# Vision transformer tower with patch embedding, attention and grouped expert feed-forward layers

A Trainium2 kernel in raw Bass, and a series of changes to it. Each change is traced through the code, then its result is given.

The kernel embeds image patches, runs attention, and then evaluates four groups of eight experts in 32 steps per group, four hidden chunks to an expert. SP loads weights into `w_stage`; ACT and the pool split them into fp16 high and low parts in four rotating slots of `w_hi` and `w_lo`. In each step the PE's `up` fills `bank[c]`, ACT applies the ReLU, ACT, DVE or pool form `h_hi` and `h_lo`, and `down` accumulates the expert output in bank 4 or 5. The DVE gates each output, the pool sums all but the last two of the final group, and `y_out` normalises a finished group during the next one, the final group after the loop. Counting semaphores such as `w_hi_ready`, `up_done`, `relu_done`, `split_done` and `down_done` order the engines; group 0 is unrolled and the other three run in a hardware loop.

## The inputs

The reference program's inputs, by name, type and shape:

~~~text
x: float32 [8, 1, 128, 128]
L0_tok_W1_w: float32 [128, 256]
L0_tok_W1_b: float32 [128]
L0_tok_W1_sw: float32 [128, 256]
L0_tok_W1_sb: float32 [128]
L0_tok_W2_w: float32 [128, 256]
L0_tok_W2_b: float32 [128]
L0_tok_W2_sw: float32 [128, 256]
L0_tok_W2_sb: float32 [128]
L0_tok_W3_w: float32 [128, 128]
L0_tok_W3_b: float32 [128]
L0_tok_eps_in1: float32 [256]
L0_tok_eps_out1: float32 [128]
L0_tok_eps_in2: float32 [256]
L0_tok_eps_out2: float32 [128]
L0_attn_Wqkv: float32 [384, 128]
L0_attn_bqkv: float32 [384]
L0_attn_Wproj: float32 [128, 128]
L0_attn_bproj: float32 [128]
L0_ffn_ln_g: float32 [128]
L0_ffn_ln_b: float32 [128]
L0_ffn_wg_group: float32 [128, 4]
L0_ffn_wg_inner: float32 [4, 128, 8]
L0_ffn_W1: float32 [4, 8, 128, 512]
L0_ffn_b1: float32 [4, 8, 512]
L0_ffn_W2: float32 [4, 8, 512, 128]
L0_ffn_b2: float32 [4, 8, 128]
L0_ffn_gln_g: float32 [4, 128]
L0_ffn_gln_b: float32 [4, 128]
~~~

## The kernel

This version passes the check below. Parts that the changes do not touch are left out, as marked.

~~~python
from contextlib import ExitStack
import numpy as np
import concourse.bass as bass
from concourse import mybir
F32 = mybir.dt.float32
F16 = mybir.dt.float16
ALU = mybir.AluOpType
ACT = mybir.ActivationFunctionType
AX = mybir.AxisListType
P = 128
IMG, PIX, PATCH = 8, 128, 16
SIDE = PIX // PATCH
L = SIDE * SIDE
N = IMG * L
NC = N // P
FEAT = PATCH * PATCH
KF = FEAT // P
D = 128
HEADS = 8
HD = D // HEADS
G, E, H = 4, 8, 512
HC = H // P
SETS = G + 1
EPS = 1e-5
TINY = 2.0 ** -60
B2_AT, W_AT = HC, 8
WCOLS = W_AT + 2 * H
WSPLIT = 4
AHEAD = 2
STEPS = E * HC
LAG = 6
OUT_LAG = 2
RING = 8
ACT_HIGH = (0, 2)
BACK_STEP = 11
Y_ROOT_STEP = 18
MASKS, DVE_MASKS = HEADS // 2, 3
UNITS = 2 * HEADS // MASKS
EARLY = 5
GATES_STEP = 8
SEED_STEP = 12
LOGITS_STEP = 1
GAP_STEP = 3
WARM = (11, 15, 17, 3, 15, 6)
PT_BANK = [6, 7, 0, 1]
ATTN_BANK, SUM_BANK = [2, 4], [3, 5]
PROJ_BANK = [6, 0, 7, 1]
H0_BANK = [4, 5, 0, 1]
def columns(parts):
    at, where = 0, {}
    for name, width in parts:
        where[name] = slice(at, at + width)
        at += width
    return where, at
TOK_PARTS = [("noise_in", KF * 2), ("noise_out", 2), ("noise_row", 2 * D), ("b", 2), ("sb", 2), ("w", KF * 2 * D),
             ("sw", KF * 2 * D)]
MID_PARTS = [("w3T", D), ("b3", D), ("pe", D), ("ident", D), ("wqkvT", 6 * D), ("bqkv", 4), ("bv_cols", P),
             ("cos", L), ("sin", L), ("headmask", HEADS // 2), ("parmask", D), ("wprojT", D), ("bproj", D)]
FFN_PARTS = [("wg", G), ("wgi", G * E), ("ln_g", 1), ("ln_b", 1), ("order", E), ("gln_g", G * D), ("gln_b", D)]
TOK_AT, TOK_W = columns(TOK_PARTS)
MID_AT, MID_W = columns(MID_PARTS)
FFN_AT, FFN_W = columns(FFN_PARTS)
def vit_tower(nc, tok_in, x_in, mid_in, ffn_in, experts, out):
    ctx = ExitStack()
    with ctx:
        def sb(name, shape, dt=F32):
            return ctx.enter_context(nc.sbuf_tensor(name, shape, dt))
        def sem(name):
            return ctx.enter_context(nc.semaphore(name))
        bank = [ctx.enter_context(nc.psum_tensor(f"bank{i}", [P, 512], F32)) for i in range(8)]
        gates_dram = nc.dram_tensor("gates_t", [G * E, N], F32)
        tok = sb("tok", [P, TOK_W])
        patches = sb("patches", [P, KF, N])
        mid = sb("mid", [P, MID_W])
        ffn = sb("ffn", [P, FFN_W])
        def tk(name):
            return tok[:, TOK_AT[name]]
        def md(name):
            return mid[:, MID_AT[name]]
        def ff(name):
            return ffn[:, FFN_AT[name]]
        NOISE = KF * 2 + 2 + 2 * D
        noise_abs = sb("noise_abs", [P, NOISE])
        noise_log = sb("noise_log", [P, NOISE])
        noise_f = sb("noise_f", [P, NOISE])
        w_noise = sb("w_noise", [P, KF * 2 * D])
        w_noisy = sb("w_noisy", [P, KF * 2 * D])
        b_noisy = sb("b_noisy", [P, 2])
        gate_in = sb("gate_in", [P, N])
        gate_cap = sb("gate_cap", [P, N])
        gate_u = sb("gate_u", [P, N])
        gate_n = sb("gate_n", [P, N])
        gate_in_inner = sb("gate_in_inner", [P, N])
        ln_bias = sb("ln_bias", [P, 2])
        warm = sb("warm", [P, N], F16)
        gate_r = sb("gate_r", [P, N])
        gated = sb("gated", [P, N])
        pe_b3 = sb("pe_b3", [P, D])
        h0 = sb("h0", [P, NC, D])
        h0_bproj = sb("h0_bproj", [P, NC, D])
        stats = sb("stats", [P, NC, 6])
        mv = sb("mv", [P, NC, 2])
        small = sb("small", [P, 8, NC])
        xhat = sb("xhat", [P, NC, D])
        xhatT = sb("xhatT", [P, N])
# ... lines 106 to 136 left out
        w_stage = sb("w_stage", [P, E, WCOLS])
        minus_b1 = sb("minus_b1", [P, E, HC])
        w_hi = sb("w_hi", [P, WSPLIT, 2 * H], F16)
        w_lo = sb("w_lo", [P, WSPLIT, 2 * H], F16)
        relu = probs_both[:].rearrange("p t c n -> p (t c) n")
        h_hi = shifted[:].rearrange("p c n -> p (c n)").bitcast(F16).rearrange("p (t c n) -> p t c n", t=2, c=HC)
        h_lo = h_lo_store[:].rearrange("p c n -> p (c n)").bitcast(F16).rearrange("p (t c n) -> p t c n", t=2, c=HC)
        o_gated = sb("o_gated", [P, 2, N])
        moe_accT = sb("moe_accT", [P, N])
# ... lines 146 to 152 left out
        tok_landed, mid_landed, ffn_landed = sem("tok_landed"), sem("mid_landed"), sem("ffn_landed")
        w_landed = [sem(f"w_landed{i}") for i in range(E)]
        iw_landed = [sem(f"iw_landed{i}") for i in range(E)]
        gates_stored, out_stored = sem("gates_stored"), sem("out_stored")
# ... lines 157 to 185 left out
        act_hi_done = sem("act_hi_done")
        hi_done, split_done, down_done = sem("hi_done"), sem("split_done"), sem("down_done")
        o_gated_ready, o_summed = sem("o_gated_ready"), sem("o_summed")
        yT_mm, y_var_ready, y_root_ready, yT_read = sem("yT_mm"), sem("y_var_ready"), sem("y_root_ready"), sem("yT_read")
# ... lines 190 to 192 left out
        def half_cols(half):
            return slice(half * N // 2, (half + 1) * N // 2)
        block = ctx.enter_context(nc.Block())
        def wide(ap, shape):
            return ap.to_broadcast(shape)
        def reuse(eng, signal, count):
            if not isinstance(count, int) or count > 0:
                eng.wait_ge(signal, count)
        def from_psum(g, s):
            return s % HC in ACT_HIGH and not (isinstance(g, int) and s < EARLY)
        def high_made(eng, g, s):
            e, c = divmod(s, HC)
            others = [x for x in range(HC) if x not in ACT_HIGH]
            if c in ACT_HIGH:
                eng.wait_ge(act_hi_done, g * (E * len(ACT_HIGH)) + (e * len(ACT_HIGH) + ACT_HIGH.index(c) + 1))
            else:
                eng.wait_ge(hi_done, g * (E * len(others)) + (e * len(others) + others.index(c) + 1))
        @block.sync
        def _(sync):
# ... lines 212 to 216 left out
            sync.dma_start(mid[:], mid_in).then_inc(mid_landed, 16)
            sync.dma_start(w_stage[:, 0, :], experts[0]).then_inc(w_landed[0], 16)
            sync.dma_start(ffn[:], ffn_in).then_inc(ffn_landed, 16)
            for e in range(1, E):
                sync.dma_start(w_stage[:, e, :], experts[e]).then_inc(w_landed[e], 16)
            sync.wait_ge(gatesT_ready, 1)
            sync.dma_start(gates_dram[:, :], gatesT[0:G * E, :]).then_inc(gates_stored, 16)
# ... lines 224 to 226 left out
            with sync.Fori(1, G) as g:
                for e in range(E):
# ... lines 229 to 231 left out
                    sync.sem_inc(held, 1)
                    sync.dma_start(w_stage[:, e, :], experts[bass.ds(expert, 1), :, :].squeeze(0)).then_inc(w_landed[e], 16)
                    sync.dma_start(iw_rows[:, e, :], gates_dram[bass.ds(expert, 1), :].to_broadcast([P, N])).then_inc(iw_landed[e], 16)
            for e in range(AHEAD):
                sync.wait_ge(w_lo_ready, (G - 1) * E + e + 1)
                sync.wait_ge(relu_done, (G - 1) * STEPS + HC * (e + 1))
                sync.dma_start(w_stage[:, e, 0:HC], experts[e, :, 0:HC]).then_inc(w_landed[e], 16)
            for half in range(2):
                sync.wait_ge(out_ready, 2 * half + 2)
# ... lines 241 to 243 left out
        def _(pe):
            def keep_warm(n, spare):
                for _ in range(n):
                    nc.tensor.matmul(bank[spare][:], warm[:, 0:P], warm[:], start=True, stop=True)
# ... lines 248 to 328 left out
            def gate_logits():
                pe.wait_ge(wgi_lo_ready, 1)
                for c in range(NC):
                    cols = slice(c * P, (c + 1) * P)
                    dst = bank[6][:, 128 + c * G * E:128 + (c + 1) * G * E]
                    nc.tensor.matmul(dst, z_hi[:, cols], wgi_hi[:], start=True, stop=False)
                    nc.tensor.matmul(dst, z_lo[:, cols], wgi_hi[:], start=False, stop=False)
                    nc.tensor.matmul(dst, z_hi[:, cols], wgi_lo[:], start=False, stop=True)
                pe.wait_ge(zhatT_ready, 2)
                for c in range(NC):
                    mm = nc.tensor.matmul(bank[6][:, c * G:(c + 1) * G], zhatT[:, c * P:(c + 1) * P], ff("wg"), start=True, stop=True)
                mm.then_inc(logits_mm, 1)
            def up(g, s):
                e, c = divmod(s, HC)
                if c == 0:
                    pe.wait_ge(w_hi_ready, g * E + (e + 1))
                    pe.wait_ge(w_lo_ready, g * E + (e + 1))
                reuse(pe, split_done if from_psum(g, s - HC) else relu_done, g * STEPS + (s + 1 - HC))
                cols = slice(c * P, (c + 1) * P)
                nc.tensor.matmul(bank[c][:], w_hi[:, e % WSPLIT, cols], z_hi[:], start=True, stop=False)
                nc.tensor.matmul(bank[c][:], w_hi[:, e % WSPLIT, cols], z_lo[:], start=False, stop=False)
                nc.tensor.matmul(bank[c][:], w_lo[:, e % WSPLIT, cols], z_hi[:], start=False, stop=True).then_inc(up_done, 1)
            def down(g, s):
                e, c = divmod(s, HC)
                pe.wait_ge(split_done, g * STEPS + (s + 1))
                if c == 0:
                    reuse(pe, o_gated_ready, g * E + (e - 1))
                cols = slice(H + c * D, H + (c + 1) * D)
                o = bank[4 + e % 2]
                nc.tensor.matmul(o[:], w_hi[:, e % WSPLIT, cols], h_hi[:, e % 2, c, :], start=(c == 0), stop=False)
                nc.tensor.matmul(o[:], w_hi[:, e % WSPLIT, cols], h_lo[:, e % 2, c, :], start=False, stop=False)
                nc.tensor.matmul(o[:], w_lo[:, e % WSPLIT, cols], h_hi[:, e % 2, c, :], start=False, stop=(c == HC - 1)).then_inc(down_done, 1)
            def back(g):
                pe.wait_ge(o_summed, g * E)
                for c in range(NC):
                    nc.tensor.transpose(bank[6][:, c * P:(c + 1) * P], moe_sumT[:, c * P:(c + 1) * P], ident).then_inc(yT_mm, 1)
            def back_last(part):
                for c in range(NC):
                    cols = slice(c * P, (c + 1) * P)
                    if part == 0:
                        if c == 0:
                            pe.wait_ge(o_summed, G * E - 2)
                            pe.wait_ge(relu_done, G * STEPS)
                        nc.tensor.matmul(bank[c][:, 0:P], moe_accT[:, cols], ident, start=True, stop=False)
                    if part == 1:
# ... lines 374 to 379 left out
            def gates_turn():
                pe.wait_ge(gates_ready, 1)
                for c in range(NC):
                    mm = nc.tensor.transpose(bank[7][0:SETS * E, c * P:(c + 1) * P], gates[:, c].rearrange("p s e -> p (s e)"), ident)
                mm.then_inc(gatesT_mm, 1)
            def out_bias():
                pe.wait_ge(gatesT_ready, 1)
                for c in range(NC):
                    mm = nc.tensor.matmul(bank[7][:, c * P:(c + 1) * P], gatesT[:, c * P:(c + 1) * P],
                                          ffn[0:SETS * E, FFN_AT["gln_b"]], start=True, stop=True)
                mm.then_inc(seed_out_mm, 1)
            def group(g):
                for s in range(STEPS):
                    if isinstance(g, int):
                        if s == 0:
                            pe.wait_ge(z_hi_ready, 2)
# ... lines 396 to 420 left out
        def _(act):
            chain = [0]
            def link(ins):
                chain[0] += 1
                ins.then_inc(act_chain, 1)
                act.wait_ge(act_chain, chain[0])
            def root(src, tmp, dst, ready):
                link(nc.scalar.activation(tmp, src, ACT.Ln))
                nc.scalar.activation(dst, tmp, ACT.Exp, scale=-0.5).then_inc(ready, 1)
            def split_hi(e):
                nc.scalar.activation(minus_b1[:, e, :], w_stage[:, e, 0:HC], ACT.Copy, scale=-1.0).then_inc(minus_b1_ready, 1)
                nc.scalar.activation(w_hi[:, e % WSPLIT, :], w_stage[:, e, W_AT:], ACT.Copy).then_inc(w_hi_ready, 1)
            act.preload_act_table_set("natural_log_exp_and_others")
            act.wait_ge(constants_set, 1)
# ... lines 435 to 437 left out
            def gate_exp(half):
                act.wait_ge(cap_ready, half + 1)
                nc.scalar.activation(gate_u[:, half_cols(half)], gate_cap[:, half_cols(half)], ACT.Exp).then_inc(u_ready, 1)
            def gate_copy(half):
                nc.scalar.activation(gate_in[:, half_cols(half)], bank[half][:, 0:N // 2], ACT.Identity, bias=b_noisy[:, 0:1]).then_inc(gate_copied, 1)
            def denominator(half):
                act.wait_ge(n_ready, half + 1)
                link(nc.scalar.activation(gate_cap[:, half_cols(half)], gate_n[:, half_cols(half)], ACT.Ln, bias=ln_bias[:, 1:2]))
                nc.scalar.activation(gate_r[:, half_cols(half)], gate_cap[:, half_cols(half)], ACT.Exp, scale=-1.0).then_inc(denom_inverse, 1)
            gate_exp(0)
            gate_copy(0)
            gate_exp(1)
            gate_copy(1)
            denominator(0)
            denominator(1)
            for e in range(2):
                act.wait_ge(w_landed[e], 16)
                split_hi(e)
            act.wait_ge(ffn_landed, 16)
            nc.scalar.activation(wgi_hi[:], ff("wgi"), ACT.Copy).then_inc(wgi_hi_ready, 1)
            act.wait_ge(var_ready, 1)
            root(small[:, 0, :], small[:, 1, :], small[:, 2, :], root_ready)
            for half in range(2):
                act.wait_ge(xhatT_mm, 2 * half + 2)
                nc.scalar.activation(xhatT[:, half_cols(half)], bank[6 + half][:, half_cols(half)], ACT.Copy).then_inc(xhatT_ready, 1)
            for e in range(2, WSPLIT):
                act.wait_ge(w_landed[e], 16)
                split_hi(e)
            act.wait_ge(k_ready, 1)
            for h in range(DVE_MASKS, MASKS):
                nc.scalar.activation(k_heads[:, :, h, :], qkT[:, 1, :].rearrange("p (b l) -> p b l", b=IMG), ACT.Copy,
                                     scale=mid[:, MID_AT["headmask"].start + h:MID_AT["headmask"].start + h + 1]).then_inc(k_heads_act, 1)
            for i in range(2):
                act.wait_ge(v_mm, i + 1)
                nc.scalar.activation(v_heads[:, 4 * i:4 * i + 4, :], bank[i][:].rearrange("p (b d) -> p b d", b=4), ACT.Copy).then_inc(v_ready, 1)
            def turned_out(c):
                act.wait_ge(probsT_mm, c + 1)
                nc.scalar.activation(probsT[:, c, :], bank[PT_BANK[c]][:], ACT.Copy).then_inc(probsT_ready, 1)
            def inverse_sums(half):
                cols = slice(half * N // 2, (half + 1) * N // 2)
                act.wait_ge(sums_mm, 2 * half + 2)
                link(nc.scalar.activation(sum_log[:, cols], bank[SUM_BANK[half]][:, cols], ACT.Ln))
                nc.scalar.activation(sum_inv[:, cols], sum_log[:, cols], ACT.Exp, scale=-1.0).then_inc(sums_inverse, 1)
            for c in range(NC):
                act.wait_ge(shifted_ready, c + 1)
                nc.scalar.activation(probs[:, c, :], shifted[:, c, :], ACT.Exp, scale=float(HD) ** -0.5).then_inc(probs_ready, 1)
                if c >= 1:
                    turned_out(c - 1)
            turned_out(NC - 1)
            inverse_sums(0)
            inverse_sums(1)
            act.wait_ge(var_ready, 3)
            root(small[:, 0:2, :], small[:, 2:4, :], small[:, 4:6, :], root_ready)
            for half in range(2):
                act.wait_ge(zT_ready, half + 1)
                nc.scalar.activation(z_hi[:, half_cols(half)], zT[:, half_cols(half)], ACT.Copy).then_inc(z_hi_ready, 1)
            for half in range(2):
                nc.scalar.activation(zhatT[:, half_cols(half)], bank[4 + half][:, half_cols(half)], ACT.Copy).then_inc(zhatT_ready, 1)
            def y_root(g):
                act.wait_ge(y_var_ready, g)
                if isinstance(g, int):
                    act.wait_ge(y_var_ready, g)
                nc.scalar.activation(y_small[:, 1, :], y_small[:, 0, :], ACT.Ln).then_inc(y_root_ready, 1)
                act.wait_ge(y_root_ready, 2 * g - 1)
                nc.scalar.activation(y_small[:, 2, :], y_small[:, 1, :], ACT.Exp, scale=-0.5).then_inc(y_root_ready, 1)
            def group(g):
                for s in range(STEPS):
                    e, c = divmod(s, HC)
                    if isinstance(g, int) and s == GATES_STEP + 1:
                        act.wait_ge(gatesT_mm, 1)
                        nc.scalar.activation(gatesT[:], bank[7][0:SETS * E, :], ACT.Copy).then_inc(gatesT_ready, 1)
                    act.wait_ge(up_done, g * STEPS + (s + 1))
                    reuse(act, split_done, g * STEPS + (s + 1 - RING))
                    high_done = act_hi_done if c in ACT_HIGH else hi_done
                    b1 = w_stage[:, e, c:c + 1]
                    if from_psum(g, s):
                        reuse(act, down_done, g * STEPS + (s + 1 - 2 * HC))
                        nc.scalar.activation(h_hi[:, e % 2, c, :], bank[c][:], ACT.Relu, bias=b1).then_inc(high_done, 1)
                        high_made(act, g, s)
                        act.wait_ge(minus_b1_ready, g * E + (e + 1))
                        nc.scalar.activation(relu[:, s % RING, :], h_hi[:, e % 2, c, :], ACT.Identity, bias=minus_b1[:, e, c:c + 1]).then_inc(relu_done, 1)
                    else:
                        nc.scalar.activation(relu[:, s % RING, :], bank[c][:], ACT.Relu, bias=b1).then_inc(relu_done, 1)
                        if isinstance(g, int) and s < EARLY:
                            act.wait_ge(relu_done, g * STEPS + (s + 1))
                            nc.scalar.activation(h_hi[:, e % 2, c, :], relu[:, s % RING, :], ACT.Copy).then_inc(high_done, 1)
                    if c == 2 and (not isinstance(g, int) or e + AHEAD >= WSPLIT):
                        n = e + AHEAD
                        act.wait_ge(w_landed[n % E], g * 16 + 16 * (1 + n // E))
                        reuse(act, down_done, g * STEPS + HC * (n - WSPLIT + 1))
                        split_hi(n % E)
                    if isinstance(g, int) and s == GAP_STEP:
                        act.wait_ge(gap_ready, 1)
                        nc.scalar.activation(top[:, 5, :], top[:, 4, :], ACT.Exp).then_inc(gap_exp, 1)
                    if s == Y_ROOT_STEP and not isinstance(g, int):
                        y_root(g)
            group(0)
            with act.Fori(1, G) as g:
                group(g)
            y_root(G)
        @block.gpsimd
        def _(pool):
            def split_lo(e):
                nc.gpsimd.tensor_tensor(w_lo[:, e % WSPLIT, :], w_stage[:, e, W_AT:], w_hi[:, e % WSPLIT, :], ALU.subtract).then_inc(w_lo_ready, 1)
            nc.gpsimd.memset(warm[:], 1.0).then_inc(pool_chain, 1)
            nc.gpsimd.memset(ln_bias[:, 0:1], TINY).then_inc(pool_chain, 1)
            nc.gpsimd.memset(ln_bias[:, 1:2], 2.0).then_inc(pool_chain, 1)
            pool.wait_ge(pool_chain, 3)
            pool.sem_inc(constants_set, 1)
            for half in range(2):
                cols = half_cols(half)
                pool.wait_ge(m_ready, half + 1)
                nc.gpsimd.tensor_tensor(gate_in_inner[:, cols], gate_in_inner[:, cols], gate_n[:, cols], ALU.mult).then_inc(mn_ready, 1)
            for e in range(2):
                pool.wait_ge(w_hi_ready, e + 1)
                split_lo(e)
            pool.wait_ge(wgi_hi_ready, 1)
            nc.gpsimd.tensor_tensor(wgi_lo[:], ff("wgi"), wgi_hi[:], ALU.subtract).then_inc(wgi_lo_ready, 1)
            pool.wait_ge(mid_landed, 16)
            pool.wait_ge(h0_ready, NC)
            nc.gpsimd.tensor_tensor(h0_bproj[:], h0[:], md("bproj").unsqueeze(1).to_broadcast([P, NC, D]), ALU.add).then_inc(h0b_ready, 1)
            pool.wait_ge(rot_ready, 2)
            nc.gpsimd.tensor_tensor(qkT[:, 0, :], rot_a[:, 0, :], rot_b[:, 0, :], ALU.add).then_inc(q_ready, 1)
            for e in range(2, WSPLIT):
                pool.wait_ge(w_hi_ready, e + 1)
                split_lo(e)
            for s in range(EARLY):
                high_made(pool, 0, s)
                nc.gpsimd.tensor_tensor(h_lo[:, s // HC % 2, s % HC, :], relu[:, s % RING, :], h_hi[:, s // HC % 2, s % HC, :], ALU.subtract).then_inc(split_done, 1)
            def sum_output(g, e):
                if isinstance(g, int):
                    g, e = g + e // E, e % E
                pool.wait_ge(o_gated_ready, g * E + (e + 1))
                if not (isinstance(g, int) and g == 0 and e == 0):
                    pool.wait_ge(o_summed, g * E + e)
                pool.sem_inc(held, 1)
                nc.gpsimd.tensor_tensor(moe_sumT[:] if e % E == E - 1 else moe_accT[:], zT[:] if e % E == 0 else moe_accT[:], o_gated[:, e % 2, :], ALU.add).then_inc(o_summed, 1)
            def group(g):
                for e in range(E):
                    if not isinstance(g, int) or e + AHEAD >= WSPLIT:
                        pool.wait_ge(w_hi_ready, g * E + (e + AHEAD + 1))
                        split_lo((e + AHEAD) % E)
                    if not isinstance(g, int) or e >= OUT_LAG:
                        sum_output(g, e - OUT_LAG)
            group(0)
            with pool.Fori(1, G) as g:
                group(g)
        @block.vector
        def _(dve):
            chain = [0]
            def link(ins):
                chain[0] += 1
                ins.then_inc(dve_chain, 1)
                dve.wait_ge(dve_chain, chain[0])
            def newton(ve, y, t, out_):
                link(nc.vector.scalar_tensor_tensor(t, y, -0.5, y, ALU.mult, ALU.mult))
                link(nc.vector.tensor_tensor(t, t, ve, ALU.mult))
                link(nc.vector.scalar_tensor_tensor(out_, t, 1.5, y, ALU.add, ALU.mult))
            def variance():
                for c in range(NC):
                    ins = nc.vector.bn_aggr(mv[:, c, :], stats[:, c, :])
                link(ins)
                nc.vector.tensor_scalar(small[:, 0, :], mv[:, :, 1], EPS, None, ALU.add).then_inc(var_ready, 1)
# ... lines 601 to 629 left out
            def gate_inner(half):
                cols = half_cols(half)
                dve.wait_ge(inner_mm, half + 1)
                dve.wait_ge(gate_copied, half + 1)
                dve.wait_ge(n_ready, half + 1)
                nc.vector.scalar_tensor_tensor(gate_in_inner[:, cols], bank[2 + half][:, 0:N // 2], b_noisy[:, 1:2], gate_in[:, cols], ALU.add, ALU.mult).then_inc(m_ready, 1)
# ... lines 636 to 735 left out
            chain[0] += 2
            nc.vector.memset(logits[:, :, G, G:E], -1e30).then_inc(dve_chain, 1)
            dve.wait_ge(logits_mm, 1)
            nc.vector.tensor_tensor(logits[:, :, G, 0:G], bank[6][:, 0:NC * G].rearrange("p (c g) -> p c g", c=NC),
                                    small[:, 3, :].unsqueeze(2).to_broadcast([P, NC, G]), ALU.mult).then_inc(dve_chain, 1)
            link(nc.vector.tensor_copy(logits[:].rearrange("p c s e -> p c (s e)")[:, :, 0:G * E],
                                       bank[6][:, 128:128 + NC * G * E].rearrange("p (c x) -> p c x", c=NC)))
            link(nc.vector.tensor_reduce(top[:, 0, :], flat(logits), AX.X, ALU.max))
            link(nc.vector.tensor_tensor(flat(equal), flat(logits), spread(top[:, 0, :]), ALU.is_equal))
            link(nc.vector.tensor_tensor(flat(key), flat(equal), order, ALU.mult))
            link(nc.vector.tensor_reduce(top[:, 1, :], flat(key), AX.X, ALU.max))
            link(nc.vector.tensor_tensor(flat(first), flat(key), spread(top[:, 1, :]), ALU.is_equal))
            link(nc.vector.scalar_tensor_tensor(flat(rest), flat(first), -1e38, flat(logits), ALU.mult, ALU.add))
            link(nc.vector.tensor_reduce(top[:, 2, :], flat(rest), AX.X, ALU.max))
            nc.vector.tensor_tensor(top[:, 4, :], top[:, 2, :], top[:, 0, :], ALU.subtract).then_inc(gap_ready, 1)
            link(nc.vector.tensor_tensor(flat(equal), flat(rest), spread(top[:, 2, :]), ALU.is_equal))
            link(nc.vector.tensor_tensor(flat(key), flat(equal), order, ALU.mult))
            link(nc.vector.tensor_reduce(top[:, 3, :], flat(key), AX.X, ALU.max))
            link(nc.vector.tensor_tensor(flat(second), flat(key), spread(top[:, 3, :]), ALU.is_equal))
            dve.wait_ge(gap_exp, 1)
            link(nc.vector.tensor_scalar(top[:, 6, :], top[:, 5, :], 1.0, None, ALU.add))
            link(nc.vector.reciprocal(top[:, 7, :], top[:, 6, :]))
            link(nc.vector.tensor_tensor(top[:, 6, :], top[:, 5, :], top[:, 7, :], ALU.mult))
            link(nc.vector.tensor_tensor(flat(first), flat(first), spread(top[:, 7, :]), ALU.mult))
            link(nc.vector.tensor_tensor(flat(second), flat(second), spread(top[:, 6, :]), ALU.mult))
            nc.vector.tensor_tensor(flat(gates), flat(first), flat(second), ALU.add).then_inc(gates_ready, 1)
            def seed_out():
                dve.wait_ge(out_seeded, NC)
                dve.wait_ge(seed_out_mm, 1)
                link(nc.vector.tensor_tensor(out_acc[:], bank[7][:].rearrange("p (c d) -> p c d", c=NC), out_acc[:], ALU.add))
            def high(g, s):
                e, c = divmod(s, HC)
                dve.wait_ge(relu_done, g * STEPS + (s + 1))
                reuse(dve, down_done, g * STEPS + (s + 1 - 2 * HC))
                nc.vector.tensor_copy(h_hi[:, e % 2, c, :], relu[:, s % RING, :]).then_inc(hi_done, 1)
            def low(g, s):
                e, c = divmod(s, HC)
                high_made(dve, g, s)
                if from_psum(g, s):
                    dve.wait_ge(relu_done, g * STEPS + (s + 1))
                    dve.wait_ge(minus_b1_ready, g * E + (e + 1))
                    nc.vector.scalar_tensor_tensor(h_lo[:, e % 2, c, :], bank[c][:], minus_b1[:, e, c:c + 1], relu[:, s % RING, :],
                                                   ALU.max, ALU.subtract).then_inc(split_done, 1)
                else:
                    nc.vector.tensor_tensor(h_lo[:, e % 2, c, :], relu[:, s % RING, :], h_hi[:, e % 2, c, :], ALU.subtract).then_inc(split_done, 1)
            def gate_last():
                dve.wait_ge(down_done, G * STEPS)
                dve.wait_ge(iw_landed[E - 1], G * 16)
                dve.wait_ge(o_summed, G * E - 2)
                for c in range(NC):
                    cols = slice(c * P, (c + 1) * P)
                    nc.vector.scalar_tensor_tensor(o_gated[:, (E - 1) % 2, cols], bank[4 + (E - 1) % 2][:, cols], w_stage[:, E - 1, B2_AT:B2_AT + 1],
                                                   iw_rows[:, E - 1, cols], ALU.add, ALU.mult).then_inc(last_gated, 1)
            def gate_output(g, e):
                dve.wait_ge(down_done, g * STEPS + HC * (e + 1))
                dve.wait_ge(iw_landed[e % E], g * 16 + (16 if e >= 0 else 0))
                reuse(dve, o_summed, g * E + (e - 1))
                nc.vector.scalar_tensor_tensor(o_gated[:, e % 2, :], bank[4 + e % 2][:], w_stage[:, e % E, B2_AT:B2_AT + 1], iw_rows[:, e % E, :], ALU.add, ALU.mult).then_inc(o_gated_ready, 1)
            def y_chunk(g, c):
                return bank[c][:, 0:P] if isinstance(g, int) else bank[6][:, c * P:(c + 1) * P]
            YLINKS = 8
            Y_PARTS = 5
            Y_AT = {13: 0, 16: 1, 18: 2, 21: 3, 24: 4}
            def y_link(ins, g, n):
                ins.then_inc(yT_read, 1)
                dve.wait_ge(yT_read, g * YLINKS + (n + 1 - YLINKS))
            def y_out(g, part):
                if part == 0:
                    for c in range(NC):
                        dve.wait_ge(yT_mm, (g - 1) * NC + (c + 1) if isinstance(g, int) else g * NC)
                        ins = nc.vector.bn_stats(y_stats[:, c, :], y_chunk(g, c))
                    y_link(ins, g, 0)
                if part == 1:
                    dve.sem_inc(held, 1)
                    for c in range(NC):
                        ins = nc.vector.bn_aggr(y_mv[:, c, :], y_stats[:, c, :])
                    y_link(ins, g, 1)
                    nc.vector.tensor_scalar(y_small[:, 0, :], y_mv[:, :, 1], EPS, None, ALU.add).then_inc(y_var_ready, 1)
                if part == 2:
                    for c in range(NC):
                        if isinstance(g, int):
                            gain = ffn[:, FFN_AT["gln_g"].start + (g - 1) * D:FFN_AT["gln_g"].start + g * D]
                        else:
                            gain = ff("gln_g").rearrange("p (g d) -> p g d", g=G)[:, bass.ds(g - 1, 1), :].rearrange("p a d -> p (a d)")
                        ins = nc.vector.scalar_tensor_tensor(y_gain[:, c, :], y_chunk(g, c), y_mv[:, c, 0:1], gain, ALU.subtract, ALU.mult)
                    y_link(ins, g, 2)
                if part == 3:
                    dve.wait_ge(y_root_ready, 2 * g)
                    y = y_small[:, 2, :]
                    y_link(nc.vector.scalar_tensor_tensor(y_small[:, 3, :], y, -0.5, y, ALU.mult, ALU.mult), g, 3)
                    y_link(nc.vector.tensor_tensor(y_small[:, 3, :], y_small[:, 3, :], y_small[:, 0, :], ALU.mult), g, 4)
                    y_link(nc.vector.scalar_tensor_tensor(y_small[:, 4, :], y_small[:, 3, :], 1.5, y, ALU.add, ALU.mult), g, 5)
                    if isinstance(g, int):
                        gw = gates[:, :, G, g - 1]
                    else:
                        gw = gates[:, :, G, bass.ds(g - 1, 1)].rearrange("p c a -> p (c a)")
                    y_link(nc.vector.tensor_tensor(y_small[:, 5, :], y_small[:, 4, :], gw, ALU.mult), g, 6)
                if part == 4:
                    for c in range(NC):
                        ins = nc.vector.scalar_tensor_tensor(out_acc[:, c, :], y_gain[:, c, :], y_small[:, 5, c:c + 1], out_acc[:, c, :], ALU.mult, ALU.add)
                        if isinstance(g, int) and c < NC - 1:
                            ins.then_inc(out_ready, 1)
                    y_link(ins, g, 7)
            def group(g):
                for s in range(STEPS):
                    if isinstance(g, int) and s < EARLY:
                        continue
                    if isinstance(g, int) and s == EARLY:
                        dve.wait_ge(split_done, EARLY)
                    if s % HC not in ACT_HIGH:
                        high(g, s)
                    low(g, s)
                    if isinstance(g, int):
                        if s == SEED_STEP + 2:
                            seed_out()
                    if s % HC == 2 and (s >= 2 * HC or not isinstance(g, int)):
                        gate_output(g, s // HC - 2)
                    if not isinstance(g, int) and s in Y_AT:
                        y_out(g, Y_AT[s])
            group(0)
            with dve.Fori(1, G) as g:
                group(g)
            gate_output(G, -2)
            gate_last()
            for part in range(Y_PARTS):
                y_out(G, part)
            nc.vector.engine_nop().then_inc(out_ready, 1)
def shape_tables():
# ... lines 864 to 875 left out
    order = np.tile(np.arange(E, 0, -1, dtype=np.float32), (P, 1))
    return {"pe": np.concatenate([pe] * (P // L)), "cos": cos, "sin": sin, "headmask": headmask,
            "parmask": parmask, "order": order, "ident": np.eye(P, dtype=np.float32)}
def kernel(**inputs):
# ... lines 880 to 883 left out
    def rows(v):
        return np.broadcast_to(v.reshape(1, -1), (P, v.size))
    def pack(parts, values):
        return np.ascontiguousarray(np.concatenate([values[n].reshape(P, w) for n, w in parts], axis=1))
    def feat(wa, wb):
        return np.stack([wa, wb]).reshape(2, D, KF, P).transpose(3, 2, 0, 1)
# ... lines 890 to 916 left out
    experts = np.concatenate([
        a["L0_ffn_b1"].reshape(G * E, HC, P).transpose(0, 2, 1),
        a["L0_ffn_b2"].reshape(G * E, D, 1), np.zeros((G * E, P, W_AT - HC - 1), np.float32),
        a["L0_ffn_W1"].reshape(G * E, D, H),
        a["L0_ffn_W2"].reshape(G * E, HC, P, D).transpose(0, 2, 1, 3).reshape(G * E, P, H)], axis=2)
    arrays = {"tok_in": pack(TOK_PARTS, tok), "x_in": np.ascontiguousarray(x), "mid_in": pack(MID_PARTS, mid), "ffn_in": pack(FFN_PARTS, ffn),
              "experts_in": np.ascontiguousarray(experts)}
    nc = bacc.Bacc("TRN2", target_bir_lowering=False, num_devices=1)
    args = [nc.dram_tensor(n, v.shape, F32, kind="ExternalInput").ap() for n, v in arrays.items()]
    out = nc.dram_tensor("out", (N, D), F32, kind="ExternalOutput").ap()
# ... lines 927 to 930 left out
~~~

## The check

Each version is built for the chip and then run in the instruction-level simulator with its race detector on. The run must end, and the outputs must be finite and agree with the reference within bounds. A version can fail by a data race (a PSUM bank conflict among them), a semaphore race, a deadlock, NaN or inf, wrong values, a read of memory that it has not written, or a refusal by the build. The simulator fills memory that was never written with NaN and refuses most reads of bytes that still belong to an earlier tile.

## Change 1, to the kernel above

~~~diff
--- before.py
+++ after.py
@@ -31,7 +31,7 @@
 LAG = 6
 OUT_LAG = 2
 RING = 8
-ACT_HIGH = (0, 2)
+ACT_HIGH = (1, 3)
 BACK_STEP = 11
 Y_ROOT_STEP = 18
 MASKS, DVE_MASKS = HEADS // 2, 3
@@ -40,7 +40,7 @@
 GATES_STEP = 8
 SEED_STEP = 12
 LOGITS_STEP = 1
-GAP_STEP = 3
+GAP_STEP = 4
 WARM = (11, 15, 17, 3, 15, 6)
 PT_BANK = [6, 7, 0, 1]
 ATTN_BANK, SUM_BANK = [2, 4], [3, 5]
@@ -506,6 +506,11 @@
                     if isinstance(g, int) and s == GATES_STEP + 1:
                         act.wait_ge(gatesT_mm, 1)
                         nc.scalar.activation(gatesT[:], bank[7][0:SETS * E, :], ACT.Copy).then_inc(gatesT_ready, 1)
+                    if c == HC - 1 and (not isinstance(g, int) or e + AHEAD >= WSPLIT):
+                        n = e + AHEAD
+                        act.wait_ge(w_landed[n % E], g * 16 + 16 * (1 + n // E))
+                        reuse(act, down_done, g * STEPS + HC * (n - WSPLIT + 1))
+                        split_hi(n % E)
                     act.wait_ge(up_done, g * STEPS + (s + 1))
                     reuse(act, split_done, g * STEPS + (s + 1 - RING))
                     high_done = act_hi_done if c in ACT_HIGH else hi_done
@@ -521,7 +526,7 @@
                         if isinstance(g, int) and s < EARLY:
                             act.wait_ge(relu_done, g * STEPS + (s + 1))
                             nc.scalar.activation(h_hi[:, e % 2, c, :], relu[:, s % RING, :], ACT.Copy).then_inc(high_done, 1)
-                    if c == 2 and (not isinstance(g, int) or e + AHEAD >= WSPLIT):
+                    if c == HC - 1 and (not isinstance(g, int) or e + AHEAD >= WSPLIT):
                         n = e + AHEAD
                         act.wait_ge(w_landed[n % E], g * 16 + 16 * (1 + n // E))
                         reuse(act, down_done, g * STEPS + HC * (n - WSPLIT + 1))
@@ -795,7 +800,7 @@
                 return bank[c][:, 0:P] if isinstance(g, int) else bank[6][:, c * P:(c + 1) * P]
             YLINKS = 8
             Y_PARTS = 5
-            Y_AT = {13: 0, 16: 1, 18: 2, 21: 3, 24: 4}
+            Y_AT = {13: 0, 17: 1, 20: 2, 24: 3, 28: 4}
             def y_link(ins, g, n):
                 ins.then_inc(yT_read, 1)
                 dve.wait_ge(yT_read, g * YLINKS + (n + 1 - YLINKS))
~~~

The change sets `ACT_HIGH` to (1, 3), shifts `GAP_STEP` and `Y_AT`, and calls `split_hi` before and after the step where `c == HC - 1` instead of after `c == 2`. Two things are to be checked: whether every `w_hi_ready` count matches the expert that `split_lo` and `up` expect, and whether `low` has finished reading `bank[3]` before `back_last` writes it.

Before the groups `split_hi` runs for experts 0 to 3, so `w_hi_ready` stands at 4. The condition first holds at step 11 of group 0, with `e` = 2 and `n` = 4. The top call writes `w_hi` slot 0 and raises the count to 5. That releases the pool, whose `split_lo(4)` waits for 5 and reads slot 0. The call at the end of step 11 writes slot 0 again. Its waits, `w_landed[4]` at 16 and `down_done` at 4, were already met by the top call and say nothing of that read. `high_made(act, g, s)` between the calls orders only ACT's own writes, `minus_b1` included. The read and the second write race. The rewritten bytes are equal, but the count is now 6 with expert 5 unsplit, and `split_lo(5)` waits for just 6.

With `ACT_HIGH` at (1, 3), `low` of step 31 reads `bank[3]` after `relu_done` 128, the count that also releases `back_last`. That second fault lies in the last group; the race on `w_hi` comes first, in group 0.

Verdict: it fails with a data race.

Result: the version failed with a data race.

~~~text
RaceCondition: Single-core race (core 0)
WRITE(w_hi) without proper synchronization with prior op READ(w_hi) which is Pool instruction #23, but this WRITE is only synchronized with Pool instructions through #22.
Prior Instruction I-1864 :  PL TensorTensor wait:S[w_hi_ready]>=5 out=[dt.float16@w_lo_set:[[4096, 128], [1, 1024]]] in=[dt.float32@w_stage_set+4136:[[8256, 128], [1, 1024]], dt.float16@w_hi_set:[[4096, 128], [1, 1024]]] op=AluOpType.subtract  update:S[w_lo_ready]++1
Current Instruction I-1308 : ACT Activation out=[dt.float16@w_hi_set:[[4096, 128], [1, 1024]]] in=[dt.float32@w_stage_set+4136:[[8256, 128], [1, 1024]], 0, 1, 0] func=ActivationFunctionType.Copy  update:S[w_hi_ready]++1
~~~

## Change 2, to the kernel above

~~~diff
--- before.py
+++ after.py
@@ -31,7 +31,7 @@
 LAG = 6
 OUT_LAG = 2
 RING = 8
-ACT_HIGH = (0, 2)
+ACT_HIGH = (1, 3)
 BACK_STEP = 11
 Y_ROOT_STEP = 18
 MASKS, DVE_MASKS = HEADS // 2, 3
@@ -40,7 +40,7 @@
 GATES_STEP = 8
 SEED_STEP = 12
 LOGITS_STEP = 1
-GAP_STEP = 3
+GAP_STEP = 4
 WARM = (11, 15, 17, 3, 15, 6)
 PT_BANK = [6, 7, 0, 1]
 ATTN_BANK, SUM_BANK = [2, 4], [3, 5]
@@ -506,6 +506,11 @@
                     if isinstance(g, int) and s == GATES_STEP + 1:
                         act.wait_ge(gatesT_mm, 1)
                         nc.scalar.activation(gatesT[:], bank[7][0:SETS * E, :], ACT.Copy).then_inc(gatesT_ready, 1)
+                    if c == HC - 1 and (not isinstance(g, int) or e + AHEAD >= WSPLIT):
+                        n = e + AHEAD
+                        act.wait_ge(w_landed[n % E], g * 16 + 16 * (1 + n // E))
+                        reuse(act, down_done, g * STEPS + HC * (n - WSPLIT + 1))
+                        split_hi(n % E)
                     act.wait_ge(up_done, g * STEPS + (s + 1))
                     reuse(act, split_done, g * STEPS + (s + 1 - RING))
                     high_done = act_hi_done if c in ACT_HIGH else hi_done
@@ -521,11 +526,6 @@
                         if isinstance(g, int) and s < EARLY:
                             act.wait_ge(relu_done, g * STEPS + (s + 1))
                             nc.scalar.activation(h_hi[:, e % 2, c, :], relu[:, s % RING, :], ACT.Copy).then_inc(high_done, 1)
-                    if c == 2 and (not isinstance(g, int) or e + AHEAD >= WSPLIT):
-                        n = e + AHEAD
-                        act.wait_ge(w_landed[n % E], g * 16 + 16 * (1 + n // E))
-                        reuse(act, down_done, g * STEPS + HC * (n - WSPLIT + 1))
-                        split_hi(n % E)
                     if isinstance(g, int) and s == GAP_STEP:
                         act.wait_ge(gap_ready, 1)
                         nc.scalar.activation(top[:, 5, :], top[:, 4, :], ACT.Exp).then_inc(gap_exp, 1)
@@ -795,7 +795,7 @@
                 return bank[c][:, 0:P] if isinstance(g, int) else bank[6][:, c * P:(c + 1) * P]
             YLINKS = 8
             Y_PARTS = 5
-            Y_AT = {13: 0, 16: 1, 18: 2, 21: 3, 24: 4}
+            Y_AT = {13: 0, 17: 1, 20: 2, 24: 3, 28: 4}
             def y_link(ins, g, n):
                 ins.then_inc(yT_read, 1)
                 dve.wait_ge(yT_read, g * YLINKS + (n + 1 - YLINKS))
~~~

The change sets `ACT_HIGH` to (1, 3), shifts `GAP_STEP` and `Y_AT`, and moves `split_hi` from the end of step `c == 2` to the top of step `c == HC - 1`. Two things are to be checked: whether the last `low` has finished reading `bank[3]` before `back_last` writes it, and whether `y_root`, now ahead of `split_hi`, gets `y_var_ready` without a circular wait.

With `ACT_HIGH` at (1, 3), `from_psum` holds at step 31 of the last group, so `low` reads `bank[3]` there once `relu_done` is 3 * 32 + 32 = 128. `back_last` writes `bank[c][:, 0:P]`, `c` up to 3, behind `pe.wait_ge(o_summed, G * E - 2)`, which is 30, and `pe.wait_ge(relu_done, G * STEPS)`, which is 128. Sum 30 belongs to expert 5 and rests on `gate_output(g, 5)`, issued by the DVE at step 30, ahead of `low(g, 31)`. ACT's increment to 128 releases `low` and the PE alike. Both guards can therefore be met while `bank[3]` is being read. The place of `back_last` in the PE's stream is not printed, but behind `down(g, 31)`, which waits for `split_done` 128, its wait for `relu_done` 128 would have no use. The Trainium skill's page "PSUM — Partial Sum Buffer" makes such a pair a collision with wrong data on the chip.

`y_root` waits at the end of ACT step 18. Part 1 of `y_out` runs at DVE step 17 and needs `relu_done` from no ACT step after 17. `split_hi(6)` after it serves `up(g, 24)` and pool iteration 4, on which part 1 does not rest, so no circle forms. The unordered write of `bank[3]` remains.

Verdict: it fails with a data race.

Result: the version failed with a data race.

~~~text
PsumBankConflict: PSUM bank conflict (core 0): PE WRITE(bank3) and the earlier DVE READ(bank3) both use PSUM bank 3, partitions 0-31, and nothing orders them: the earlier instruction is DVE instruction #393 and engine PE is only synchronized with DVE instructions through #392. Two engines may not access one 2048-byte PSUM bank within the same 32-partition quadrant at the same time, reads included and whether or not their bytes overlap (here partitions 0-127 on DVE and 0-127 on PE): the bank is one single-ported RAM per partition and the hardware does not arbitrate. On trn2 the NEFF runs to completion and NRT reports TRAINIUM_NC_ERROR_TYPE_PSUM_COLLISION (NRT_EXEC_COMPLETED_WITH_ERR, code 1004), a colliding read can return corrupted data and a colliding Activation or DVE write is mostly dropped; measured for every pairing of a PE write, an Activation read or write and a DVE read or write in one block, clean across quadrants and across banks. Order the two with a semaphore wait, or put them on different banks. (neuron-cc's scheduler fences such pairs, in a pass concourse does not run; Tile serializes the accesses to each PSUM bank.)
[cut]
~~~

## Change 3, to the kernel above

~~~diff
--- before.py
+++ after.py
@@ -506,6 +506,11 @@
                     if isinstance(g, int) and s == GATES_STEP + 1:
                         act.wait_ge(gatesT_mm, 1)
                         nc.scalar.activation(gatesT[:], bank[7][0:SETS * E, :], ACT.Copy).then_inc(gatesT_ready, 1)
+                    if c == HC - 1 and (not isinstance(g, int) or e + AHEAD >= WSPLIT):
+                        n = e + AHEAD
+                        act.wait_ge(w_landed[n % E], g * 16 + 16 * (1 + n // E))
+                        reuse(act, down_done, g * STEPS + HC * (n - WSPLIT + 1))
+                        split_hi(n % E)
                     act.wait_ge(up_done, g * STEPS + (s + 1))
                     reuse(act, split_done, g * STEPS + (s + 1 - RING))
                     high_done = act_hi_done if c in ACT_HIGH else hi_done
@@ -521,7 +526,7 @@
                         if isinstance(g, int) and s < EARLY:
                             act.wait_ge(relu_done, g * STEPS + (s + 1))
                             nc.scalar.activation(h_hi[:, e % 2, c, :], relu[:, s % RING, :], ACT.Copy).then_inc(high_done, 1)
-                    if c == 2 and (not isinstance(g, int) or e + AHEAD >= WSPLIT):
+                    if c == HC - 1 and (not isinstance(g, int) or e + AHEAD >= WSPLIT):
                         n = e + AHEAD
                         act.wait_ge(w_landed[n % E], g * 16 + 16 * (1 + n // E))
                         reuse(act, down_done, g * STEPS + HC * (n - WSPLIT + 1))
~~~

The change replaces the `split_hi` call after step `c == 2` with two calls, one before and one after the step where `c == HC - 1`. Two things are to be checked: whether each write of a `w_hi` slot is ordered against the reads of it by `split_lo`, `up` and `down`, and whether `w_hi_ready` and `minus_b1_ready` advance once per expert as their waiters count.

The condition first holds at step 11 of group 0, with `n` = 4. The top call writes `minus_b1[:, 4, :]` and `w_hi` slot 0; the call at the end of the step writes both again. `split_lo(4)` waits for `w_hi_ready` 5, raised by the top call, and reads slot 0. The second call waits for `w_landed[4]` at 16 and `down_done` at 4, both already met, so that read and the second slot write are unordered.

Each call raises both counts, so `w_hi_ready` reaches 6 with expert 5 unsplit, and `split_lo(5)`, which waits for 6, can take slot 1 while it holds expert 1. An earlier fault comes first, since `split_hi` starts with `minus_b1`. Step 11 has `c` = 3, outside `ACT_HIGH`, so between the calls ACT waits for `up_done` 12 and `split_done` 4, neither resting on the top call. The two ACT writes of `minus_b1[:, 4, :]` have no semaphore that orders them. They carry equal bytes, so that pair alone would not harm a chip; the doubled counts could.

Verdict: it fails with a data race.

Result: the version failed with a data race.

~~~text
RaceCondition: Single-core race (core 0)
WRITE(minus_b1) without proper synchronization with prior op WRITE(minus_b1) which is Activation instruction #66, but this WRITE is only synchronized with Activation instructions through #64.
Prior Instruction I-1297 : ACT Activation wait:S[down_done]>=4 out=[dt.float32@minus_b1_set+16:[[32, 128], [1, 4]]] in=[dt.float32@w_stage_set+4128:[[8256, 128], [1, 4]], 0, -1, 0] func=ActivationFunctionType.Copy  update:S[minus_b1_ready]++1
Current Instruction I-1304 : ACT Activation wait:S[down_done]>=4 out=[dt.float32@minus_b1_set+16:[[32, 128], [1, 4]]] in=[dt.float32@w_stage_set+4128:[[8256, 128], [1, 4]], 0, -1, 0] func=ActivationFunctionType.Copy  update:S[minus_b1_ready]++1
~~~

## Change 4, to the kernel above

~~~diff
--- before.py
+++ after.py
@@ -40,7 +40,7 @@
 GATES_STEP = 8
 SEED_STEP = 12
 LOGITS_STEP = 1
-GAP_STEP = 3
+GAP_STEP = 4
 WARM = (11, 15, 17, 3, 15, 6)
 PT_BANK = [6, 7, 0, 1]
 ATTN_BANK, SUM_BANK = [2, 4], [3, 5]
@@ -506,6 +506,11 @@
                     if isinstance(g, int) and s == GATES_STEP + 1:
                         act.wait_ge(gatesT_mm, 1)
                         nc.scalar.activation(gatesT[:], bank[7][0:SETS * E, :], ACT.Copy).then_inc(gatesT_ready, 1)
+                    if c == HC - 1 and (not isinstance(g, int) or e + AHEAD >= WSPLIT):
+                        n = e + AHEAD
+                        act.wait_ge(w_landed[n % E], g * 16 + 16 * (1 + n // E))
+                        reuse(act, down_done, g * STEPS + HC * (n - WSPLIT + 1))
+                        split_hi(n % E)
                     act.wait_ge(up_done, g * STEPS + (s + 1))
                     reuse(act, split_done, g * STEPS + (s + 1 - RING))
                     high_done = act_hi_done if c in ACT_HIGH else hi_done
@@ -521,11 +526,6 @@
                         if isinstance(g, int) and s < EARLY:
                             act.wait_ge(relu_done, g * STEPS + (s + 1))
                             nc.scalar.activation(h_hi[:, e % 2, c, :], relu[:, s % RING, :], ACT.Copy).then_inc(high_done, 1)
-                    if c == 2 and (not isinstance(g, int) or e + AHEAD >= WSPLIT):
-                        n = e + AHEAD
-                        act.wait_ge(w_landed[n % E], g * 16 + 16 * (1 + n // E))
-                        reuse(act, down_done, g * STEPS + HC * (n - WSPLIT + 1))
-                        split_hi(n % E)
                     if isinstance(g, int) and s == GAP_STEP:
                         act.wait_ge(gap_ready, 1)
                         nc.scalar.activation(top[:, 5, :], top[:, 4, :], ACT.Exp).then_inc(gap_exp, 1)
@@ -795,7 +795,7 @@
                 return bank[c][:, 0:P] if isinstance(g, int) else bank[6][:, c * P:(c + 1) * P]
             YLINKS = 8
             Y_PARTS = 5
-            Y_AT = {13: 0, 16: 1, 18: 2, 21: 3, 24: 4}
+            Y_AT = {13: 0, 17: 1, 20: 2, 24: 3, 28: 4}
             def y_link(ins, g, n):
                 ins.then_inc(yT_read, 1)
                 dve.wait_ge(yT_read, g * YLINKS + (n + 1 - YLINKS))
~~~

The change sets `GAP_STEP` to 4, moves `split_hi` from the end of step `c == 2` to the top of step `c == HC - 1`, and spreads `Y_AT` over later steps. Two things are to be checked: whether `y_var_ready` from `y_out` can arrive while `y_root` holds back `split_hi`, and whether `gap_exp` is reached without ACT needing work that waits behind it on the DVE.

`y_root` ends ACT step 18, waiting for `y_var_ready` at `g`; `split_hi(6)` follows at the top of step 19 and raises `w_hi_ready` to `g * 8 + 7`. The DVE raises `y_var_ready` in part 1 at step 17, which needs `relu_done` `g * 32 + 18` from ACT step 17. Its last `gate_output` before that, at step 14, needs `down_done` `g * 32 + 8`, and ACT's own step 18 has already passed `g * 32 + 11`. It also needs `o_summed` `g * 8`, made in the pool's iteration 1 behind `w_hi_ready` `g * 8 + 4`, from the top of ACT step 7. Count `g * 8 + 7` is asked for by `up(g, 24)` and pool iteration 4. Part 1 does not rest on the call held back. At every other step the end of `c == 2` and the top of `c == HC - 1` are adjacent on ACT. Parts 2 to 4 keep their order inside the group, so `bank[6]` is read before the `gate_output` of the next group's step 6 that lets `back` rewrite it.

`gap_exp` comes at the end of ACT step 4 of group 0. Steps 0 to 4 are below `EARLY` = 5: ACT makes their `h_hi`, the pool their `h_lo`, and `up(0, 4)` waits for `relu_done` 1. `gap_ready` precedes the DVE's wait for `gap_exp`, so ACT needs nothing behind it.

Verdict: it passes the check.

Result: the version passed the check.

## Change 5, to the kernel above

~~~diff
--- before.py
+++ after.py
@@ -521,7 +521,7 @@
                         if isinstance(g, int) and s < EARLY:
                             act.wait_ge(relu_done, g * STEPS + (s + 1))
                             nc.scalar.activation(h_hi[:, e % 2, c, :], relu[:, s % RING, :], ACT.Copy).then_inc(high_done, 1)
-                    if c == 2 and (not isinstance(g, int) or e + AHEAD >= WSPLIT):
+                    if c == HC - 1 and (not isinstance(g, int) or e + AHEAD >= WSPLIT):
                         n = e + AHEAD
                         act.wait_ge(w_landed[n % E], g * 16 + 16 * (1 + n // E))
                         reuse(act, down_done, g * STEPS + HC * (n - WSPLIT + 1))
~~~

The change moves the in-loop `split_hi` call from the end of step `c == 2` to the end of step `c == HC - 1`. Two things are to be checked: whether `w_hi_ready` still rises before any engine whose progress ACT needs blocks on it, and whether the `down_done` wait still covers every reader of the `w_hi` slot and `minus_b1` column being rewritten.

At the end of step 4e + 3 `split_hi` takes `n` = e + 2 and raises `w_hi_ready` to `g * 8 + e + 3`. `up` asks for that at step 4e + 8; the pool asks for it in iteration `e`, whose sum feeds `gate_output(g, e)` at DVE step 4e + 10. The call needs `down_done` `g * 32 + 4e - 4`. In the unchanged PE stream that `down` stands ahead of `up` at 4e + 8: that `up` waits for the split of step 4e + 4, for which ACT needs `down_done` `g * 32 + 4e - 3`. So the wait is met before the PE can block on the new count. `back(g)`, at PE step 11 by `BACK_STEP`, needs iteration 1 and so the call of ACT step 7. `y_root`, now ahead of `split_hi(6)`, needs part 1 from DVE step 16, ahead of step 26.

Slot `n % WSPLIT` held expert e - 2, and 4e - 4 counts its last `down`. Matmuls complete in program order, as the Trainium skill's page "TensorE: Matmul & The Clock Gate" states, so its `up` reads are finished; `up` had waited for `w_lo_ready`, so its `split_lo` is too. Column `n % E` of `minus_b1` served expert n - 8, whose ACT and DVE readers precede `split_done`, which `down` waited for. Every reader is covered.

Verdict: it passes the check.

Result: the version passed the check.

## Change 6, on top of change 4

~~~diff
--- before.py
+++ after.py
@@ -795,7 +795,7 @@
                 return bank[c][:, 0:P] if isinstance(g, int) else bank[6][:, c * P:(c + 1) * P]
             YLINKS = 8
             Y_PARTS = 5
-            Y_AT = {13: 0, 17: 1, 20: 2, 24: 3, 28: 4}
+            Y_AT = {13: 0, 16: 1, 18: 2, 21: 3, 24: 4}
             def y_link(ins, g, n):
                 ins.then_inc(yT_read, 1)
                 dve.wait_ge(yT_read, g * YLINKS + (n + 1 - YLINKS))
~~~

The change returns `Y_AT` to its earlier steps while `split_hi` stays at the top of step `c == HC - 1`. Two things are to be checked: whether `y_out` part 3 gets `y_root_ready` at its earlier step without a circular wait between DVE and ACT, and whether `y_out` part 1 raises `y_var_ready` without needing the `split_hi` that follows `y_root`.

`y_out` part 3 runs at DVE step 21 and waits for `y_root_ready` at `2 * g`. That step first runs `high(g, 21)`, which waits for `relu_done` `g * 32 + 22`, raised by ACT in step 21. ACT issues both instructions of `y_root` at the end of step 18, before step 21, and they need `y_var_ready` from part 1, which the DVE has passed at step 16. When the DVE reaches part 3, ACT is already beyond `y_root` and owes it nothing, so no circle forms.

Part 1 at step 16 needs `relu_done` `g * 32 + 17`, from ACT step 16. `gate_output` at step 14 needs `o_summed` `g * 8`, as does `back(g)`, which feeds part 0 at step 13. The pool makes that sum in iteration 1 after `w_hi_ready` `g * 8 + 4`, raised at the top of ACT step 7. The call after `y_root` is `split_hi(6)` at step 19, count `g * 8 + 7`, asked for by `up(g, 24)` and pool iteration 4. `y_var_ready` therefore arrives without that call.

Verdict: it passes the check.

Result: the version passed the check.
